# Order of the tail work on the Vector and Tensor engines, where the last group's token mixing overlaps the previous group's feed-forward results

A Trainium2 kernel in raw Bass, reviewed for correctness before it was run.

## The reference

~~~python
import numpy as np
import jax
import jax.numpy as jnp
def _softmax(x, axis=-1):
    return jax.nn.softmax(x, axis=axis)
def _gelu(x):
    return jax.nn.gelu(x, approximate=True)
def _silu(x):
    return jax.nn.silu(x)
def _sigmoid(x):
    return jax.nn.sigmoid(x)
def _layernorm(x, axis=-1, eps=1e-05):
    m = jnp.mean(x, axis=axis, keepdims=True)
    v = jnp.var(x, axis=axis, keepdims=True)
    return (x - m) / jnp.sqrt(v + eps)
def _scatter_add(tgt, idx, src, axis=0):
    return tgt.at[idx].add(src)
def _segment_sum(src, seg, n):
    return jax.ops.segment_sum(src, seg, n)
kernel_name = 'mk_vit_tower_d1_tok_img1024_r4_37e685'
def setup_inputs(seed: int=0):
    np.random.seed(seed)
    _w = jnp.asarray
    def _rec_inputs():
        import jax
        import jax.numpy as jnp
        _rk = jax.random.key(seed)
        x = -0.00016672 + 0.999947 * jax.random.normal(jax.random.fold_in(_rk, 1), (64, 3, 96, 96), jnp.float32)
        return x
    x = _rec_inputs()
    def _L0_tok_setup():
        import jax, jax.numpy as jnp
        import numpy as np
        PATCH = 16
        def _patchify(x, p):
            B, C, H, W = x.shape
            nh, nw = (H // p, W // p)
            x = x.reshape(B, C, nh, p, nw, p)
            x = x.transpose(0, 2, 4, 1, 3, 5)
            return x.reshape(B, nh * nw, C * p * p)
        key = jax.random.key(seed)
        k1, k2, k3, k4, k5 = jax.random.split(key, 5)
        B, C, H = (64, 3, 96)
        d_model = 256
        p = PATCH
        num_patches = (H // p) ** 2
        in_dim = p * p * C
        x = jax.random.normal(k1, (B, C, H, H), dtype=jnp.float32)
        bound = 1.0 / np.sqrt(in_dim)
        W = jax.random.uniform(k2, (d_model, in_dim), dtype=jnp.float32, minval=-bound, maxval=bound)
        b = jax.random.uniform(k3, (d_model,), dtype=jnp.float32, minval=-bound, maxval=bound)
        cls_token = jax.random.normal(k4, (1, 1, d_model), dtype=jnp.float32)
        pos_enc = jax.random.normal(k5, (1, num_patches + 1, d_model), dtype=jnp.float32)
        return {'x': x, 'W': W, 'b': b, 'cls_token': cls_token, 'pos_enc': pos_enc}
    _L0_tok_all = _L0_tok_setup()
    _L0_tok_in = {k: v for k, v in _L0_tok_all.items() if k in ('W', 'b', 'cls_token', 'pos_enc')}
    del _L0_tok_all
    def _L0_attn_setup():
        import jax, jax.numpy as jnp
        import numpy as np
        from jax import lax
        LN_EPS = 1e-05
        B, T, C = (4, 1024, 256)
        def _layernorm(x, w, b):
            mu = jnp.mean(x, axis=-1, keepdims=True)
            var = jnp.mean((x - mu) ** 2, axis=-1, keepdims=True)
            return (x - mu) * lax.rsqrt(var + LN_EPS) * w + b
        key = jax.random.key(seed)
        ks = jax.random.split(key, 12)
        s = 1.0 / np.sqrt(C)
        return {'x': jax.random.normal(ks[0], (B, T, C), dtype=jnp.float32), 'time_mix_k': jax.random.uniform(ks[1], (C,), dtype=jnp.float32), 'time_mix_v': jax.random.uniform(ks[2], (C,), dtype=jnp.float32), 'time_mix_r': jax.random.uniform(ks[3], (C,), dtype=jnp.float32), 'time_decay': jnp.zeros((C,), dtype=jnp.float32), 'time_first': jnp.zeros((C,), dtype=jnp.float32), 'Wk': jax.random.uniform(ks[4], (C, C), jnp.float32, -s, s), 'Wv': jax.random.uniform(ks[5], (C, C), jnp.float32, -s, s), 'Wr': jax.random.uniform(ks[6], (C, C), jnp.float32, -s, s), 'Wo': jax.random.uniform(ks[7], (C, C), jnp.float32, -s, s), 'ln_w': jnp.ones((C,), dtype=jnp.float32), 'ln_b': jnp.zeros((C,), dtype=jnp.float32)}
    _L0_attn_all = _L0_attn_setup()
    _L0_attn_in = {k: v for k, v in _L0_attn_all.items() if k in ('time_mix_k', 'time_mix_v', 'time_mix_r', 'time_decay', 'time_first', 'Wk', 'Wv', 'Wr', 'Wo', 'ln_w', 'ln_b')}
    del _L0_attn_all
    def _L0_ffn_setup():
        import jax, jax.numpy as jnp
        import numpy as np
        BLOCK = 16
        _GRID = jnp.array([0.0, 0.5, 1.0, 1.5, 2.0, 3.0, 4.0, 6.0], dtype=jnp.float32)
        _MID = jnp.array([0.25, 0.75, 1.25, 1.75, 2.5, 3.5, 5.0], dtype=jnp.float32)
        def fp4_quant_dequant(x):
            shape = x.shape
            xb = x.reshape(shape[:-1] + (shape[-1] // BLOCK, BLOCK))
            scale = jnp.max(jnp.abs(xb), axis=-1, keepdims=True) / 6.0
            scale = jnp.maximum(scale, jnp.float32(1e-12))
            xn = xb / scale
            idx = jnp.searchsorted(_MID, jnp.abs(xn))
            q = _GRID[idx] * jnp.sign(xn) * scale
            return q.reshape(shape)
        def fp4_linear(x, w):
            xq = fp4_quant_dequant(x)
            wq = fp4_quant_dequant(w)
            return jnp.einsum('bsk,nk->bsn', xq, wq)
        key = jax.random.key(seed)
        k1, k2, k3, k4 = jax.random.split(key, 4)
        H, I = (256, 704)
        x = jax.random.normal(k1, (4, 1024, H), dtype=jnp.float32)
        w_gate = jax.random.normal(k2, (I, H), dtype=jnp.float32) * 0.02
        w_up = jax.random.normal(k3, (I, H), dtype=jnp.float32) * 0.02
        w_down = jax.random.normal(k4, (H, I), dtype=jnp.float32) * 0.02
        return {'x': x, 'w_gate': w_gate, 'w_up': w_up, 'w_down': w_down}
    _L0_ffn_all = _L0_ffn_setup()
    _L0_ffn_in = {k: v for k, v in _L0_ffn_all.items() if k in ('w_gate', 'w_up', 'w_down')}
    del _L0_ffn_all
    return {'x': x, 'L0_tok_W': _L0_tok_in['W'], 'L0_tok_b': _L0_tok_in['b'], 'L0_tok_cls_token': _L0_tok_in['cls_token'], 'L0_tok_pos_enc': _L0_tok_in['pos_enc'], 'L0_attn_time_mix_k': _L0_attn_in['time_mix_k'], 'L0_attn_time_mix_v': _L0_attn_in['time_mix_v'], 'L0_attn_time_mix_r': _L0_attn_in['time_mix_r'], 'L0_attn_time_decay': _L0_attn_in['time_decay'], 'L0_attn_time_first': _L0_attn_in['time_first'], 'L0_attn_Wk': _L0_attn_in['Wk'], 'L0_attn_Wv': _L0_attn_in['Wv'], 'L0_attn_Wr': _L0_attn_in['Wr'], 'L0_attn_Wo': _L0_attn_in['Wo'], 'L0_attn_ln_w': _L0_attn_in['ln_w'], 'L0_attn_ln_b': _L0_attn_in['ln_b'], 'L0_ffn_w_gate': _L0_ffn_in['w_gate'], 'L0_ffn_w_up': _L0_ffn_in['w_up'], 'L0_ffn_w_down': _L0_ffn_in['w_down']}
def reference(x, L0_tok_W, L0_tok_b, L0_tok_cls_token, L0_tok_pos_enc, L0_attn_time_mix_k, L0_attn_time_mix_v, L0_attn_time_mix_r, L0_attn_time_decay, L0_attn_time_first, L0_attn_Wk, L0_attn_Wv, L0_attn_Wr, L0_attn_Wo, L0_attn_ln_w, L0_attn_ln_b, L0_ffn_w_gate, L0_ffn_w_up, L0_ffn_w_down):
    import jax
    import jax.numpy as jnp
    def _L0_tok_ref(x, W, b, cls_token, pos_enc):
        import jax, jax.numpy as jnp
        import numpy as np
        PATCH = 16
        def _patchify(x, p):
            B, C, H, W = x.shape
            nh, nw = (H // p, W // p)
            x = x.reshape(B, C, nh, p, nw, p)
            x = x.transpose(0, 2, 4, 1, 3, 5)
            return x.reshape(B, nh * nw, C * p * p)
        B = x.shape[0]
        patches = _patchify(x, PATCH)
        proj = jnp.einsum('bnf,df->bnd', patches, W) + b
        cls = jnp.broadcast_to(cls_token, (B, 1, cls_token.shape[-1]))
        out = jnp.concatenate([cls, proj], axis=1) + pos_enc
        return out
    def _L0_attn_ref(x, time_mix_k, time_mix_v, time_mix_r, time_decay, time_first, Wk, Wv, Wr, Wo, ln_w, ln_b):
        import jax, jax.numpy as jnp
        import numpy as np
        from jax import lax
        LN_EPS = 1e-05
        B, T, C = (4, 1024, 256)
        def _layernorm(x, w, b):
            mu = jnp.mean(x, axis=-1, keepdims=True)
            var = jnp.mean((x - mu) ** 2, axis=-1, keepdims=True)
            return (x - mu) * lax.rsqrt(var + LN_EPS) * w + b
        xt = _layernorm(x, ln_w, ln_b)
        x_prev = jnp.pad(xt[:, :-1], ((0, 0), (1, 0), (0, 0)))
        decay = jax.nn.sigmoid(time_decay)
        first = jnp.exp(time_first)
        mk, mv, mr = (time_mix_k, time_mix_v, time_mix_r)
        K = jnp.einsum('btc,dc->btd', xt * mk + x_prev * (1.0 - mk), Wk)
        V = jnp.einsum('btc,dc->btd', xt * mv + x_prev * (1.0 - mv), Wv)
        R = jax.nn.sigmoid(jnp.einsum('btc,dc->btd', xt * mr + x_prev * (1.0 - mr), Wr))
        def step(state, k_t):
            state = state * decay + k_t
            return (state, state)
        _, S = lax.scan(step, jnp.zeros((x.shape[0], K.shape[-1]), x.dtype), jnp.swapaxes(K, 0, 1))
        S = jnp.swapaxes(S, 0, 1)
        rwkv = (S * first + K) * V
        y = jnp.einsum('btc,dc->btd', R * rwkv, Wo)
        return x + y
    def _L0_ffn_ref(x, w_gate, w_up, w_down):
        import jax, jax.numpy as jnp
        import numpy as np
        BLOCK = 16
        _GRID = jnp.array([0.0, 0.5, 1.0, 1.5, 2.0, 3.0, 4.0, 6.0], dtype=jnp.float32)
        _MID = jnp.array([0.25, 0.75, 1.25, 1.75, 2.5, 3.5, 5.0], dtype=jnp.float32)
        def fp4_quant_dequant(x):
            shape = x.shape
            xb = x.reshape(shape[:-1] + (shape[-1] // BLOCK, BLOCK))
            scale = jnp.max(jnp.abs(xb), axis=-1, keepdims=True) / 6.0
            scale = jnp.maximum(scale, jnp.float32(1e-12))
            xn = xb / scale
            idx = jnp.searchsorted(_MID, jnp.abs(xn))
            q = _GRID[idx] * jnp.sign(xn) * scale
            return q.reshape(shape)
        def fp4_linear(x, w):
            xq = fp4_quant_dequant(x)
            wq = fp4_quant_dequant(w)
            return jnp.einsum('bsk,nk->bsn', xq, wq)
        gate = fp4_linear(x, w_gate)
        y = fp4_linear(x, w_up)
        h = jax.nn.silu(gate) * y
        return fp4_linear(h, w_down)
    h = _L0_tok_ref(x, L0_tok_W, L0_tok_b, L0_tok_cls_token, L0_tok_pos_enc)
    h = h + _L0_attn_ref(_layernorm(h, axis=-1), L0_attn_time_mix_k, L0_attn_time_mix_v, L0_attn_time_mix_r, L0_attn_time_decay, L0_attn_time_first, L0_attn_Wk, L0_attn_Wv, L0_attn_Wr, L0_attn_Wo, L0_attn_ln_w, L0_attn_ln_b)
    h = h + _L0_ffn_ref(_layernorm(h, axis=-1), L0_ffn_w_gate, L0_ffn_w_up, L0_ffn_w_down)
    return h
_drawn_inputs = setup_inputs
def setup_inputs(seed=0):
    import zlib
    import numpy as np
    out = dict(_drawn_inputs(seed))
    spreads = {'L0_attn_time_decay': (0.0, 0.8),
     'L0_attn_time_first': (0.0, 0.8),
     'L0_attn_ln_w': (1.0, 0.6),
     'L0_attn_ln_b': (0.0, 0.473)}
    factors = {'L0_tok_b': 3.014,
     'L0_attn_time_mix_r': 5.266,
     'L0_ffn_w_gate': 4.416,
     'L0_ffn_w_up': 4.414,
     'L0_ffn_w_down': 4.403}
    for name, (base, spread) in spreads.items():
        noise = np.random.default_rng([zlib.crc32(name.encode()), seed]).standard_normal(out[name].shape)
        drawn = base * np.exp(spread * noise) if base else spread * noise
        out[name] = jnp.asarray(drawn.astype(out[name].dtype))
    for name, factor in factors.items():
        out[name] = (out[name] * factor).astype(out[name].dtype)
    return out
~~~

## The kernel before

This version passed the check below.

Parts that the change does not touch are left out, as marked.

~~~python
from contextlib import ExitStack
import concourse.bass as bass
from concourse import mybir
F32 = mybir.dt.float32
I32 = mybir.dt.int32
BF16 = mybir.dt.bfloat16
F32R = mybir.dt.float32r
ALU = mybir.AluOpType
ACT = mybir.ActivationFunctionType
AX = mybir.AxisListType
P = 128
IMAGES, CH, SIDE, PATCH = 64, 3, 96, 16
NP = SIDE // PATCH
T = NP * NP + 1
C = 256
KC = C // P
FEAT = CH * PATCH * PATCH
FC = FEAT // P
INNER = 704
IC = -(-INNER // P)
IL = INNER - (IC - 1) * P
BLK = 16
XB, HB = C // BLK, INNER // BLK
GI = 17
GROUPS = -(-IMAGES // GI)
LAST = GROUPS - 1
GI_LAST = IMAGES - LAST * GI
GT = GI * T
GT_LAST = GI_LAST * T
HALF = -(-GI // 2) * T
TILES = -(-GT // P)
PIECES = [(0, 256), (256, 256), (512, 192)]
NPC = len(PIECES)
NU = 2 * IC - 1
W_PARTS = [(0, 3), (3, 6), (6, 9), (9, NU)]
W_WIDE = 3 * C
W_SPANS = [[(0, 0, 384, 0)], [(0, 384, 320, 0), (1, 640, 64, 320)], [(1, 0, 384, 0)], [(1, 384, 256, 0)]]
EPS = 1e-5
BELOW_ONE = 1.0 - 2.0 ** -22
MAGIC = float(2 ** 22)
B_BANKS, A_BANKS = 5, 3
GU_JOBS = 2 * KC * 2
DN_JOBS = 4
B_PRE = GU_JOBS + DN_JOBS
QUADS = [(0, 0), (1, 0), (0, 1), (1, 1)]
# ... lines 46 to 85 left out
A_JOBS, B_JOBS = len(a_order()), len(b_order(TILES))
assert A_JOBS % A_BANKS == 0 and B_JOBS % B_BANKS == 0
def build(nc, patches, patches_last, w_embed, vectors, w_mix, b, cls_token, pos_enc, w_gate, w_up, w_down, out):
    out_v = out.rearrange("i t c -> (i t) c")
    ctx = ExitStack()
    with ctx:
        def sb(name, shape, dt=F32):
            return ctx.enter_context(nc.sbuf_tensor(name, shape, dt))
        def sem(name):
            return ctx.enter_context(nc.semaphore(name))
# ... lines 96 to 149 left out
        banks = [ctx.enter_context(nc.psum_tensor(f"bank{i}", [P, 512], F32)) for i in range(8)]
# ... lines 151 to 203 left out
        HEAD_VECTOR = {0: (2,), 1: (3, 4)}
        HEAD_POOL = {1: (2, 3), 2: (4,), 3: (5,)}
        HEAD_TURNS = {2: (0,), 3: (1,), 4: (2, 3)}
        HEAD_RESTS = {3: (0, 1), 4: (2, 3)}
        CREDIT = TILES
        WQ_STEPS = 6
        WP_STEPS = 3
        XQ_STEPS = 7
        PAIRS = -(-TILES // 2)
        HQ_STEPS = 7
        KV_STEPS = 2
# ... lines 215 to 543 left out
        def _(dve):
# ... lines 545 to 602 left out
                grid(w, P, nb, w_sc[:, i, 0:nb], w, q_m[:, i % 2, 0:nb * BLK], s_wq, base)
            def weights_rest(part):
                copies = w_copies(part)
                before = KC * sum(len(w_copies(i)) for i in range(part))
                for k in range(KC):
                    bank, used = b_pre(KC * part + k)
                    dve.wait_ge(s_wt, before + (k + 1) * len(copies))
                    for i, (dst, src, w) in enumerate(copies):
                        ins = nc.vector.tensor_tensor(gu_t[1][:, k, dst:dst + w], banks[bank][:, src:src + w],
                                                      gu_t[0][:, k, dst:dst + w].bitcast(F32), ALU.subtract)
                        if i == len(copies) - 1:
                            ins.then_inc(free[bank], 1)
            def x_rest(grp, j):
                n = tile(grp, j)
                bank, used = b_bank(grp, "xt", j)
                dve.wait_ge(s_xdqt, grp * TILES + j + 1)
                nc.vector.tensor_tensor(x_dqt[1][:, j % 2, :, 0:n],
                                        banks[bank][:, 0:KC * P].rearrange("p (k n) -> p k n", k=KC)[:, :, 0:n],
                                        x_dqt[0][:, j % 2, :, 0:n].bitcast(F32), ALU.subtract).then_inc(free[bank], 1)
            def embed_stats(grp, j):
                n = tile(grp, j)
                bank, used = a_bank(grp, "em", j)
                dve.wait_ge(full[bank], used + 1)
                nc.vector.bn_stats(stats1[0:n, j, :], banks[bank][0:n, 0:C]).then_inc(s_bn1, 1)
                base = 3 * (grp * TILES + j)
                dve.wait_ge(s_bn1, base + 1)
                nc.vector.memset(mark[:, :], 0.0)
                nc.vector.bn_aggr(mv1[0:n, j, :], stats1[0:n, j, :]).then_inc(s_bn1, 1)
                dve.wait_ge(s_bn1, base + 2)
                nc.vector.scalar_tensor_tensor(var1[0:n, j, :], cst[0:n, 4:6], mv1[0:n, j, 1:2], cst[0:n, 6:8],
                                               ALU.mult, ALU.add).then_inc(s_bn1, 1)
            def mix(grp, hf):
                lo, hi = halves(grp)[hf]
                for i, m in enumerate((2, 0, 1)):
                    for k in range(KC):
                        dve.wait_ge(s_mix, grp * 12 + hf * 6 + i * KC + k + 1)
                        own = mixed[:, m, k, lo:hi].rearrange("p (i t) -> p i t", t=T)[:, :, 1:T]
                        prev = xt[:, k, lo:hi].rearrange("p (i t) -> p i t", t=T)[:, :, 0:T - 1]
                        nc.vector.scalar_tensor_tensor(own, prev, one_minus[:, m, k:k + 1], own,
                                                       ALU.mult, ALU.add).then_inc(s_mixed, 1)
            def kv(grp, i):
                d, hf = QUADS[i]
                lo, hi = halves(grp)[hf]
                kb, ku = a_bank(grp, "k", i)
                vb, vu = a_bank(grp, "v", i)
                rb, ru = a_bank(grp, "r", i)
                base = (grp * 4 + i) * KV_STEPS
                w = hi - lo
                K, V = banks[kb][:, 0:w], banks[vb][:, 0:w]
                dve.wait_ge(full[kb], ku + 1)
                nc.vector.tensor_tensor_scan(s_sb[:, 0:w], decay_t[:, d, 0:w], K, 0.0,
                                             ALU.mult, ALU.add).then_inc(s_kv, 1)
                dve.wait_ge(s_kv, base + 1)
                nc.vector.scalar_tensor_tensor(sk_sb[:, 0:w], s_sb[:, 0:w], first_e[:, d:d + 1], K,
                                               ALU.mult, ALU.add).then_inc(free[kb], 1)
                dve.wait_ge(free[kb], ku + 1)
                dve.wait_ge(full[vb], vu + 1)
                nc.vector.scalar_tensor_tensor(skv_sb[:, 0:w], sk_sb[:, 0:w], 0.5, V,
                                               ALU.mult, ALU.mult).then_inc(free[vb], 1)
                dve.wait_ge(free[vb], vu + 1)
                dve.wait_ge(free[rb], ru + 1)
                nc.vector.scalar_tensor_tensor(rkv[:, d, lo:hi], r_sb[:, d, lo:hi], 1.0, skv_sb[:, 0:w],
                                               ALU.add, ALU.mult).then_inc(s_kv, 1)
            def add_mixing(grp, j):
                n = tile(grp, j)
                bank, used = a_bank(grp, "wo", j)
                base = 3 * (grp * TILES + j)
                hb, hu_ = a_bank(grp, "em", j)
                dve.wait_ge(free[hb], hu_ + 1)
                if j == TILES - 1 and not is_first(grp):
                    rb, ru = b_bank(grp - 1, "dn", j)
                    dve.wait_ge(free[rb], ru + 1)
                dve.wait_ge(full[bank], used + 1)
                nc.vector.tensor_tensor(h2[0:n, j, :], banks[bank][0:n, 0:C], hu[0:n, j, :], ALU.add).then_inc(free[bank], 1)
                dve.wait_ge(free[bank], used + 1)
                nc.vector.bn_stats(stats3[0:n, j, :], h2[0:n, j, :]).then_inc(s_bn3, 1)
                dve.wait_ge(s_bn3, base + 1)
                nc.vector.memset(mark[:, :], 0.0)
                nc.vector.bn_aggr(mv3[0:n, j, :], stats3[0:n, j, :]).then_inc(s_bn3, 1)
                dve.wait_ge(s_bn3, base + 2)
                nc.vector.tensor_scalar(ln3[0:n, j, 0:1], mv3[0:n, j, 1:2], EPS, None, ALU.add).then_inc(s_bn3, 1)
            def x_quant(grp, pair):
                j0 = 2 * pair
                k = min(2, tiles(grp) - j0)
                n = P if k == 2 else tile(grp, j0)
                base = (grp * PAIRS + pair) * XQ_STEPS
                dve.wait_ge(s_u2, grp * TILES + j0 + k)
                before = max(j0 - 2, 0)
                if before or not is_first(grp):
                    dve.wait_ge(s_xdq, 2 * (grp * TILES + before))
                v, m = q_v[0:n, 0:k * C], x_m[0:n, pair % 2, 0:k * C]
                grid(u2[0:n, j0:j0 + k, :].rearrange("p j c -> p (j c)"), n, k * XB,
                     x_sc[0:n, j0:j0 + k, :].rearrange("p j b -> p (j b)"), v, m, s_xq, base)
                add_m(x_dq[0:n, j0:j0 + k, :].rearrange("p j c -> p (j c)"), v, m, s_xq, base)
            def hidden(grp, j):
                n = tile(grp, j)
                for p, (c0, cn) in enumerate(PIECES):
                    bank, used = b_bank(grp, "gu", j, p)
                    dve.wait_ge(s_silu, NPC * (grp * TILES + j) + p + 1)
                    nc.vector.tensor_tensor(hid[0:n, c0:c0 + cn], banks[bank][0:n, cn:2 * cn],
                                            silu[0:n, c0:c0 + cn], ALU.mult).then_inc(free[bank], 1)
                dve.wait_ge(free[bank], used + 1)
            def h_quant(grp, j):
                n = tile(grp, j)
                base = (grp * TILES + j) * HQ_STEPS
                v, m = q_v[0:n, 0:INNER], q_m[0:n, j % 2, 0:INNER]
                grid(hid[0:n, :], n, HB, h_sc[0:n, j, :], v, m, s_hq, base)
                add_m(h_dq[0:n, j % 2, :], v, m, s_hq, base)
            def last_dequant():
                j = tiles(LAST) - 1
                n = tile(LAST, j)
                base = 2 * (LAST * TILES + j)
                for half, (c0, c1) in enumerate(((0, 3 * P), (3 * P, INNER))):
                    out = h_dq[0:n, j % 2, c0:c1]
                    nc.vector.tensor_tensor(out, out, q_m[0:n, j % 2, c0:c1], ALU.subtract).then_inc(s_last, 1)
                    dve.wait_ge(s_last, half + 1)
                    if half == 0:
                        dve.wait_ge(s_hdq, base)
                    nc.vector.tensor_tensor(blocks(out), blocks(out),
                                            h_sc[0:n, j, c0 // BLK:c1 // BLK].unsqueeze(2).broadcast_to(
                                                [n, (c1 - c0) // BLK, BLK]), ALU.mult).then_inc(s_hdq, 1)
            def result(grp, j):
                n = tile(grp, j)
                bank, used = b_bank(grp, "dn", j)
                if j == 0:
                    dve.wait_ge(s_out, (grp + 1) * (16 * TILES))
                dve.wait_ge(full[bank], used + 1)
                nc.vector.tensor_tensor(res[0:n, j, :], banks[bank][0:n, 0:C], h2[0:n, j, :],
                                        ALU.add).then_inc(free[bank], 1)
            def phase(a, b, slots=TILES + 1):
                if b is not None:
                    x_quant(b, 1)
                    embed_stats(a, 1)
                for j in range(slots):
                    if b is not None and j < tiles(b):
                        hidden(b, j)
                        if j + 1 < tiles(b):
                            x_rest(b, j + 1)
                        if j == 1:
                            embed_stats(a, 3)
                        if j == 3:
                            mix(a, 1)
                            kv(a, 1)
                        if j == 4:
                            add_mixing(a, 0)
                            add_mixing(a, 1)
                        h_quant(b, j)
                    if j == 0:
                        embed_stats(a, 2)
                        if b is None:
                            embed_stats(a, 3)
                    if j == 1:
                        mix(a, 0)
                        if tiles(a) > 4:
                            embed_stats(a, 4)
                    if j == 3 and b is None:
                        kv(a, 1)
                        weight_quant(5)
                    if j == 4:
                        kv(a, 3)
                        embed_stats(a + 1, 0)
                    if j == 5:
                        add_mixing(a, 2)
                        add_mixing(a, 3)
                        x_rest(a, 0)
                    if b is not None and j == 2 and tiles(b) > 4:
                        x_quant(b, 2)
                    if j == 2:
                        kv(a, 0)
                    if b is not None and 1 <= j <= tiles(b):
                        result(b, j - 1)
                    if b is None and j == 2:
                        mix(a, 1)
                    if j == 3:
                        kv(a, 2)
                        if b is None:
                            add_mixing(a, 0)
                            add_mixing(a, 1)
                    if j == 4:
                        x_quant(a, 0)
                    if j == 5:
                        if tiles(a) > 4:
                            add_mixing(a, 4)
                    if b is None:
                        for i in HEAD_VECTOR.get(j, ()):
                            weight_quant(i)
                        for i in HEAD_RESTS.get(j, ()):
                            weights_rest(i)
            weight_quant(0)
            embed_stats(0, 0)
            embed_stats(0, 1)
            weight_quant(1)
            phase(0, None)
            with dve.Fori(0, LAST - 1) as g:
                phase(g + 1, g)
            phase(LAST, LAST - 1, TILES - 1)
            hidden(LAST - 1, TILES - 1)
            add_mixing(LAST, 0)
            add_mixing(LAST, 1)
            kv(LAST, 3)
            result(LAST - 1, TILES - 2)
            x_quant(LAST, 0)
            add_mixing(LAST, 2)
            add_mixing(LAST, 3)
            x_rest(LAST, 0)
            h_quant(LAST - 1, TILES - 1)
            hidden(LAST, 0)
            x_rest(LAST, 1)
            x_quant(LAST, 1)
            bank, used = b_bank(LAST - 1, "ht", TILES - 1, 1)
            dve.wait_ge(full[bank], used + 1)
            h_quant(LAST, 0)
            result(LAST - 1, TILES - 1)
            for j in range(1, tiles(LAST)):
                hidden(LAST, j)
                if j + 1 < tiles(LAST):
                    x_rest(LAST, j + 1)
                if j >= 2:
                    bank, used = b_bank(LAST, "ht", j - 2, 1)
                    dve.wait_ge(full[bank], used + 1)
                h_quant(LAST, j)
                if j >= 2:
                    result(LAST, j - 2)
            last_dequant()
            result(LAST, tiles(LAST) - 2)
            result(LAST, tiles(LAST) - 1)
        @block.tensor
        def _(pe):
            def take(job):
                bank, used = job
                if not (isinstance(used, int) and used == 0):
                    pe.wait_ge(free[bank], used)
                return banks[bank], full[bank]
            def embed(grp, j):
                n = tile(grp, j)
                if j == 0:
                    if is_first(grp):
                        pe.wait_ge(s_w, 16)
                    else:
                        pe.wait_ge(s_x, grp * 16)
                if is_first(grp):
                    pe.wait_ge(s_x0[j], 16)
                ps, done = take(a_bank(grp, "em", j))
                for c in range(FC):
                    nc.tensor.matmul(ps[0:n, 0:C], patch_t[:, c, j * P:j * P + n], w_t[:, c, :],
                                     start=(c == 0), stop=False)
                if is_first(grp) and j < 2:
                    pe.wait_ge(s_const, 14)
                    pe.wait_ge(s_pos, 6)
                    for part in range(3):
                        last = nc.tensor.matmul(ps[0:n, 0:C], onehot[0:T, j * P:j * P + n], pos_part[:, part, :],
                                                start=False, stop=(part == 2))
                    last.then_inc(done, 1)
                    return
                if is_first(grp) and j == 2:
                    pe.wait_ge(s_pos3, 48)
                nc.tensor.matmul(ps[0:n, 0:C], onehot[:, j * P:j * P + n], pos_rows[:, :],
                                 start=False, stop=True).then_inc(done, 1)
            def z_turn(grp, j):
                n = tile(grp, j)
                pe.wait_ge(s_z, grp * TILES + j + 1)
                ps, done = take(a_bank(grp, "zt", j))
                for k in range(KC):
                    last = nc.tensor.transpose(ps[:, k * P:k * P + n], z[0:n, j, k * P:(k + 1) * P], ident[0:n, 0:n])
                last.then_inc(done, 1)
            def project(grp, i):
                d, hf = QUADS[i]
                lo, hi = halves(grp)[hf]
                for n, (kind, m) in enumerate((("r", 2), ("k", 0), ("v", 1))):
                    pe.wait_ge(s_mixed, grp * 12 + hf * 6 + KC * (n + 1))
                    ps, done = take(a_bank(grp, kind, i))
                    for k in range(KC):
                        last = nc.tensor.matmul(ps[:, 0:hi - lo], att_t[:, m, k, d * P:(d + 1) * P],
                                                mixed[:, m, k, lo:hi], start=(k == 0), stop=(k == KC - 1))
                    last.then_inc(done, 1)
            def mix_out(grp, j):
                n = tile(grp, j)
                need = 2 if j * P + n <= halves(grp)[0][1] else 4
                pe.wait_ge(s_kv, (grp * 4 + need) * KV_STEPS)
                ps, done = take(a_bank(grp, "wo", j))
                for k in range(KC):
                    last = nc.tensor.matmul(ps[0:n, 0:C], rkv[:, k, j * P:j * P + n], att_t[:, 3, k, :],
                                            start=(k == 0), stop=(k == KC - 1))
                last.then_inc(done, 1)
            def x_turn(grp, j):
                n = tile(grp, j)
                pe.wait_ge(s_xdq, 2 * (grp * TILES + j + 1))
                ps, done = take(b_bank(grp, "xt", j))
                for k in range(KC):
                    last = nc.tensor.transpose(ps[:, k * P:k * P + n], x_dq[0:n, j, k * P:(k + 1) * P], ident[0:n, 0:n])
                last.then_inc(done, 1)
            def gate_up(grp, j):
                n = tile(grp, j)
                bank, used = b_bank(grp, "xt", j)
                pe.wait_ge(free[bank], used + 1)
                for p, (c0, cn) in enumerate(PIECES):
                    ps, done = take(b_bank(grp, "gu", j, p))
                    turns = [(k, a, w) for k in range(KC) for a, w in ((0, 0), (0, 1), (1, 0))]
                    for k, a, w in turns:
                        last = nc.tensor.matmul(ps[0:n, 0:2 * cn], x_dqt[a][:, j % 2, k, 0:n],
                                                gu_t[w][:, k, 2 * c0:2 * (c0 + cn)],
                                                start=(k == a == w == 0), stop=((k, a) == (KC - 1, 1)))
                    last.then_inc(done, 1)
            def h_turn(grp, j):
                n = tile(grp, j)
                last_tile = is_last(grp) and j == tiles(grp) - 1
                for half in range(2):
                    if last_tile:
                        pe.wait_ge(s_hdq, 2 * (grp * TILES + j) + half + 1)
                    elif half == 0:
                        pe.wait_ge(s_hdq, 2 * (grp * TILES + j + 1))
                    ps, done = take(b_bank(grp, "ht", j, half))
                    for k in range(3):
                        c = 3 * half + k
                        rows = IL if c == IC - 1 else P
                        last = nc.tensor.transpose(ps[0:rows, k * P:k * P + n], h_dq[0:n, j % 2, c * P:c * P + rows],
                                                   ident[0:n, 0:n])
                    last.then_inc(done, 1)
            def down(grp, j):
                n = tile(grp, j)
                for half in range(2):
                    bank, used = b_bank(grp, "ht", j, half)
                    pe.wait_ge(free[bank], used + 1)
                ps, done = take(b_bank(grp, "dn", j))
                for c in range(IC):
                    rows = IL if c == IC - 1 else P
                    last = nc.tensor.matmul(ps[0:n, 0:C], h_dqt[0:rows, j % 2, c, 0:n], dn_t[0:rows, c, :],
                                            start=(c == 0), stop=(c == IC - 1))
                last.then_inc(done, 1)
            def weights_turn(part):
                if part == len(W_PARTS):
                    pe.wait_ge(s_wp, (part + KC) * WP_STEPS)
                    for n, (c0, c1) in enumerate(((0, 2), (2, 4), (4, 5), (5, 6))):
                        ps, done = take(b_pre(GU_JOBS + n))
                        for c in range(c0, c1):
                            rows = IL if c == IC - 1 else P
                            for d in range(KC):
                                last = nc.tensor.transpose(ps[0:rows, (c - c0) * C + d * P:(c - c0) * C + (d + 1) * P],
                                                           dn_nat[:, d, c * P:c * P + rows], ident[:, :])
                        last.then_inc(done, 1)
                    return
                pe.wait_ge(s_wp, (part + 1) * WP_STEPS)
                i0, i1 = W_PARTS[part]
                for k in range(KC):
                    ps, done = take(b_pre(KC * part + k))
                    for i in range(i0, i1):
                        last = nc.tensor.transpose(ps[:, (i - i0) * P:(i - i0 + 1) * P],
                                                   gu_nat[:, i, k * P:(k + 1) * P], ident[:, :])
                    last.then_inc(done, 1)
            def phase(a, b, slots=TILES + 1):
                for j in range(slots):
                    if b is not None and j < tiles(b):
                        gate_up(b, j)
                        if j + 1 < tiles(b):
                            x_turn(b, j + 1)
                    if j == 1:
                        z_turn(a, 0)
                        embed(a, 3)
                    if j == 2:
                        z_turn(a, 3)
                    if j == 5:
                        mix_out(a, 2)
                    if b is not None and 1 <= j <= tiles(b):
                        h_turn(b, j - 1)
                    if j == 0:
                        embed(a, 2)
                    if j == 2:
                        if tiles(a) > 4:
                            z_turn(a, 4)
                        if b is None:
                            pe.wait_ge(s_att, 16)
                        project(a, 0)
                    if j == 3:
                        project(a, 1)
                    if j == 4 and b is not None:
                        mix_out(a, 0)
                        mix_out(a, 1)
                    if j == 5:
                        mix_out(a, 3)
                    if b is not None and 1 <= j <= tiles(b):
                        down(b, j - 1)
                    if j == 1:
                        z_turn(a, 1)
                        z_turn(a, 2)
                        if tiles(a) > 4:
                            embed(a, 4)
                    if j == 3:
                        project(a, 2)
                        if b is None:
                            mix_out(a, 0)
                            mix_out(a, 1)
                    if j == 4:
                        project(a, 3)
                        embed(a + 1, 0)
                    if j == 5:
                        if tiles(a) > 4:
                            mix_out(a, 4)
                        if b is None:
                            weights_turn(4)
                        x_turn(a, 0)
                        embed(a + 1, 1)
                    if b is None:
                        for i in HEAD_TURNS.get(j, ()):
                            weights_turn(i)
            embed(0, 0)
            embed(0, 1)
            phase(0, None)
            with pe.Fori(0, LAST - 1) as g:
                phase(g + 1, g)
            phase(LAST, LAST - 1, TILES - 1)
            gate_up(LAST - 1, TILES - 1)
            h_turn(LAST - 1, TILES - 2)
            mix_out(LAST, 0)
            mix_out(LAST, 1)
            project(LAST, 3)
            down(LAST - 1, TILES - 2)
            mix_out(LAST, 2)
            mix_out(LAST, 3)
            x_turn(LAST, 0)
            gate_up(LAST, 0)
            x_turn(LAST, 1)
            h_turn(LAST - 1, TILES - 1)
            down(LAST - 1, TILES - 1)
            for j in range(1, tiles(LAST) + 2):
                if j < tiles(LAST):
                    gate_up(LAST, j)
                if j + 1 < tiles(LAST):
                    x_turn(LAST, j + 1)
                if j >= 2:
                    h_turn(LAST, j - 2)
                    down(LAST, j - 2)
def _layout(inputs):
    import numpy as np
    def on_contraction(w):
        return w.T.reshape(-1, P, w.shape[0]).transpose(1, 0, 2)
    x = inputs["x"].reshape(IMAGES, CH, NP, PATCH, NP, PATCH).transpose(1, 3, 5, 0, 2, 4)
    x = x.reshape(FC, P, IMAGES, NP * NP)
    patches = np.zeros((P, FC, IMAGES, T), x.dtype)
    patches[:, :, :, 1:] = x.transpose(1, 0, 2, 3)
    whole = patches[:, :, :LAST * GI].reshape(P, FC, LAST, GT).transpose(2, 0, 1, 3)
    att = {n: inputs["L0_attn_" + n] for n in ("time_mix_k", "time_mix_v", "time_mix_r", "ln_w", "ln_b",
                                               "time_decay", "time_first", "Wk", "Wv", "Wr", "Wo")}
    return {
        "patches": whole,
        "patches_last": patches[:, :, LAST * GI:].reshape(P, FC, GT_LAST),
        "w_embed": on_contraction(inputs["L0_tok_W"]),
        "vectors": np.stack([v.reshape(KC, P) for v in list(att.values())[:7]]).transpose(2, 0, 1),
        "w_mix": np.stack([on_contraction(w) for w in list(att.values())[7:]], axis=1),
        "b": inputs["L0_tok_b"], "cls_token": inputs["L0_tok_cls_token"], "pos_enc": inputs["L0_tok_pos_enc"],
        "w_gate": inputs["L0_ffn_w_gate"], "w_up": inputs["L0_ffn_w_up"], "w_down": inputs["L0_ffn_w_down"],
    }
def kernel(**inputs):
    import numpy as _np
    import concourse.bacc as _bacc
    from concourse import mybir as _mybir
    from concourse.bass_utils import run_bass_kernel_spmd as _run
    nc = _bacc.Bacc("TRN2", target_bir_lowering=False, num_devices=1)
    arrays, args = {}, []
    for name, a in _layout({k: _np.asarray(v) for k, v in inputs.items()}).items():
        a = _np.ascontiguousarray(a)
        arrays[f"in_{name}"] = a
        args.append(nc.dram_tensor(f"in_{name}", a.shape, _mybir.dt.from_np(a.dtype), kind="ExternalInput").ap())
    out = nc.dram_tensor("out", (64, 37, 256), _mybir.dt.float32, kind="ExternalOutput").ap()
    build(nc, *args, out)
    r = _run(nc, [arrays], core_ids=[0])
    return r.results[0]["out"]
~~~

## The change

In the drain after the main loop, the last group's mixing outputs should reach the feed-forward quantiser sooner. The Tensor engine therefore issues `mix_out(LAST, 2)` and `mix_out(LAST, 3)` before the previous group's `down(LAST - 1, TILES - 2)`. The Vector engine runs `x_quant(LAST, 0)` and `add_mixing(LAST, 2)` before it collects that down projection with `result(LAST - 1, TILES - 2)`. The result is still taken before `add_mixing(LAST, 3)` replaces the same rows of `h2`.

~~~diff
--- before.py
+++ after.py
@@ -799,11 +799,11 @@
             hidden(LAST - 1, TILES - 1)
             add_mixing(LAST, 0)
             add_mixing(LAST, 1)
             kv(LAST, 3)
-            result(LAST - 1, TILES - 2)
             x_quant(LAST, 0)
             add_mixing(LAST, 2)
+            result(LAST - 1, TILES - 2)
             add_mixing(LAST, 3)
             x_rest(LAST, 0)
             h_quant(LAST - 1, TILES - 1)
             hidden(LAST, 0)
@@ -1014,11 +1014,11 @@
             h_turn(LAST - 1, TILES - 2)
             mix_out(LAST, 0)
             mix_out(LAST, 1)
             project(LAST, 3)
-            down(LAST - 1, TILES - 2)
             mix_out(LAST, 2)
             mix_out(LAST, 3)
+            down(LAST - 1, TILES - 2)
             x_turn(LAST, 0)
             gate_up(LAST, 0)
             x_turn(LAST, 1)
             h_turn(LAST - 1, TILES - 1)
~~~

## The check

The check is the build for the chip, then a run in the instruction-level simulator with its race detector on. The run must end, and the outputs must be finite and agree with the reference within bounds. The ways it can end:

A. it passes
B. a data race: two accesses to the same memory (SBUF, PSUM or DRAM) that nothing orders, a PSUM bank conflict among them
C. a semaphore race: a wait that different increments can meet, or an increment or clear that is not ordered with a wait and can change what the wait sees
D. deadlock or hang: instructions wait on each other for ever, whether the build finds the cycle, the simulator stops, or the run times out
E. NaN or inf turns up in an output or on the way
F. wrong values: finite, but they differ from the reference by more than the check allows
G. a read of memory that was never written or still holds another tile's data, or an access out of bounds
H. the build refuses the kernel: no space, an operand or instruction that the hardware rules do not allow, or a check of the builder such as low-precision accumulation
I. the chip stops the program with an error

## The review, before the run

Sizes: TILES = 5, LAST = 3, GT_LAST = 13·37 = 481, so the last group has 4 tiles and its tile 3 has 97 rows. The moved call is `result(2, 3)`, and the moved matmuls are `down(2, 3)`.

**PSUM job order: safe.** `mix_out` takes A banks and `down` takes B banks. Within each family the Tensor engine's job order is unchanged: wo0, wo1, r3, k3, v3, wo2, wo3 for A, and gu4×3, ht3×2, dn3, xt0, gu0×3, xt1 for B. The counts in `full[bank]` and `free[bank]` therefore keep their meaning.

**Deadlock: none found.**
- `mix_out(3, 2)` ends at row 384, past the first half, so it needs all four `kv` calls. `kv(LAST, 3)` still precedes the moved `result` on the Vector engine, and `project(LAST, 3)` precedes `mix_out` on the Tensor engine.
- `add_mixing(LAST, 2)` needs wo2, which is now issued before `down`.
- `result(2, 3)` needs dn3. With five B banks, dn3 reuses the bank of gu4's first piece, which `hidden(LAST - 1, TILES - 1)` freed earlier.
- `x_turn(LAST, 1)` reuses dn3's bank. `result` frees that bank before `x_rest(LAST, 0)`, so there is no cycle.
- `x_quant(LAST, 0)` waits for `s_u2` ≥ 17 and `s_xdq` ≥ 30. Both concern earlier work, though the producers' code is not shown. A small risk remains there.

**Semaphores.** `s_bn3`, `s_kv` and `s_xq` are incremented in the same order as before. The `s_out` wait in `result` applies only at j = 0.

**h2: the doubtful buffer.** `result(2, 3)` reads `h2[0:n, j, :]` with n = 128, j = 3. `add_mixing(3, 3)` writes `h2[0:n, j, :]` with n = 97, j = 3. Program order is right, so the arithmetic should be right too. The question is what orders the write after the read has completed.

- Before the change, `x_quant(LAST, 0)` and `add_mixing(LAST, 2)` stood between the two. `add_mixing` waits on its own later increments, for example `dve.wait_ge(s_bn3, base + 2)`. Those waits imply that the earlier `result` has finished.
- After the change the two are adjacent. `add_mixing(LAST, 3)` first waits on `free[hb]` for its embed bank, which was freed long before. It then waits on `full[bank]` for wo3.
- The Tensor engine now signals wo3 before it issues `down(2, 3)`. That signal therefore cannot imply that `result(2, 3)` has run at all.
- `result` increments `free` of dn3's bank, but no Vector instruction waits for it before the overwrite.

The kernel already treats this adjacency as a hazard. In the steady loop `result(b, 4)` stands directly before `add_mixing(a, 4)`. There `add_mixing` carries `if j == TILES - 1 and not is_first(grp):` with `dve.wait_ge(free[rb], ru + 1)`. That is the Vector engine waiting for its own `result`, and its only use is to protect `h2`. The guard covers j = 4, but the new adjacency is at j = 3, where the condition is false.

The same-engine reuses of `s_sb`, `sk_sb`, `skv_sb` and `mark`, also visible, all have a completed wait between the old access and the new one. The Trainium skill's "VectorE: DVE Perf Modes" page says the pipeline drain is not a visibility fence between Vector operations. It measures read-after-write, though, so in-order hardware may tolerate this write-after-read. A detector that wants completion would not.

**Other memory: safe.** `res[:, 3]` and the dn3 bank keep their producers and consumers. `q_v` and `x_m` are not touched by `result`. Shapes, dtypes and allocations do not change, so build refusal, NaN and unwritten reads are improbable.

Least trusted place: `result(LAST - 1, TILES - 2)` directly before `add_mixing(LAST, 3)`, over `h2[0:97, 3, :]`.

Chances: A 24%, B 64%, C 2%, D 6%, E 0.5%, F 2%, G 0.5%, H 0.5%, I 0.5%.

Forecast: B

## The result

The version failed with a data race.

~~~text
RaceCondition: Single-core race (core 0)
WRITE(h2) without proper synchronization with prior op READ(h2) which is DVE instruction #584, but this WRITE is only synchronized with DVE instructions through #582.
Prior Instruction I-2350 : DVE TensorTensor wait:S[bank_full3]>=23 out=[dt.float32@res_set+768:[[1280, 128], [1, 256]]] in=[dt.float32@bank3_set:[[512, 128], [1, 256]], dt.float32@h2_set+768:[[1280, 128], [1, 256]]] op=AluOpType.add  update:S[bank_free3]++1
Current Instruction I-2353 : DVE TensorTensor wait:S[bank_full7]>=35 out=[dt.float32@h2_set+768:[[1280, 97], [1, 256]]] in=[dt.float32@bank7_set:[[512, 97], [1, 256]], dt.float32@hu_set+768:[[1280, 97], [1, 256]]] op=AluOpType.add  update:S[bank_free7]++1
~~~

## The repair

A later version passed the same check. Against the failing version:

~~~diff
--- before.py
+++ after.py
@@ -797,18 +797,20 @@
                 phase(g + 1, g)
             phase(LAST, LAST - 1, TILES - 1)
             hidden(LAST - 1, TILES - 1)
             add_mixing(LAST, 0)
             add_mixing(LAST, 1)
             kv(LAST, 3)
             x_quant(LAST, 0)
             add_mixing(LAST, 2)
             result(LAST - 1, TILES - 2)
+            bank, used = b_bank(LAST - 1, "dn", TILES - 2)
+            dve.wait_ge(free[bank], used + 1)
             add_mixing(LAST, 3)
             x_rest(LAST, 0)
             h_quant(LAST - 1, TILES - 1)
             hidden(LAST, 0)
             x_rest(LAST, 1)
             x_quant(LAST, 1)
             bank, used = b_bank(LAST - 1, "ht", TILES - 1, 1)
             dve.wait_ge(full[bank], used + 1)
             h_quant(LAST, 0)
~~~

## Why

**The fault.** The change puts `result(LAST - 1, TILES - 2)` directly before `add_mixing(LAST, 3)` on the Vector engine. Both use tile slot 3 of `h2`. `result` reads `h2[0:n, j, :]` as the residual of group 2. `add_mixing` overwrites the same slot with the mixing output of group 3. GI_LAST is 13, so GT_LAST is 481 and the last tile has 481 − 384 = 97 rows.

The message shows this pair. I-2350 adds `bank3_set` and `h2_set+768` over 128 rows into `res_set+768`. I-2353 adds `bank7_set` and `hu_set+768` into `h2_set+768` over 97 rows. The offset 768 is 3 · 256, which is slot 3.

**What should have ordered them.** `add_mixing(LAST, 3)` has two waits before its write.
- `dve.wait_ge(free[hb], hu_ + 1)` concerns the embedding bank of that tile, freed earlier.
- `dve.wait_ge(full[bank], used + 1)` is the printed `S[bank_full7]>=35`. It shows that the mixing matmul is done and says nothing of `result`.

The third wait, on the bank of the down projection, sits under `if j == TILES - 1 and not is_first(grp):`. TILES is 5, so it applies at j = 4 only. `result` does raise `bank_free3`, but the Vector engine does not wait on that increment before the write.

**The numbers in the message.** The last wait on the Vector engine's own work before `result` is `dve.wait_ge(s_bn3, base + 2)` in `add_mixing(LAST, 2)`. There base is 3 · (3 · 5 + 2) = 51, so it waits for 53, the increment of `bn_aggr`. After it come the `tensor_scalar` that raises the count to 54, then `result`. If the checker numbers only these operations, `bn_aggr` is #582, `tensor_scalar` #583 and `result` #584. That matches "only synchronized with DVE instructions through #582". The numbering is inferred, since the message ties only #584 to a printed operation.

**Why the earlier version passed.** There `x_quant(LAST, 0)` and `add_mixing(LAST, 2)` stood between the two. The waits of `add_mixing` on its own later increments (`free[bank]`, then `s_bn3`) came after `result` in the queue. As `through #582` suggests, the checker credits a wait with all Vector instructions up to the one it observes, so `result` was covered. Nothing in the code stated that dependency.

**The repair.** Two lines are added between the calls:

`bank, used = b_bank(LAST - 1, "dn", TILES - 2)`
`dve.wait_ge(free[bank], used + 1)`

The printed full wait is 23, which is `used + 1`, so `used` is 22 and the new wait is for `bank_free3` at 23. `result` itself makes that increment, on completion. The write to `h2` then starts only after the read has ended. This is a true ordering of the two accesses. It is also the same form as the existing guard at j = 4.

Both lines belong to the cure. Rebinding `bank` and `used` does no harm, because they are assigned again before their next use in the tail. The repaired version keeps the new order on both engines, so the moved `down(LAST - 1, TILES - 2)` on the Tensor engine was not at fault by itself.

**Not settled.** Whether the failing version would have given right values is not run. No timing is shown that tells whether the reordering helps.

## On a chip

Harm on a chip is not shown. The Trainium skill's "VectorE: DVE Perf Modes" page reports stale reads when a Vector operation reads what the one before it wrote with no semaphore between them, but this is a write after a read, which it does not measure in that way. If the write did overtake the read, rows 0 to 96 of the group-2 result in slot 3 could be wrong.

## The review in hindsight

The review forecast B and named the exact pair, `result(2, 3)` before `add_mixing(3, 3)` over `h2[0:97, 3, :]`. The deciding step was to list the waits of `add_mixing` and compare the two cases: "The guard covers j = 4, but the new adjacency is at j = 3, where the condition is false." It also saw that the waits of the old intervening calls had been ordering the read.

One step is true but was not needed for the forecast. The review says "The Tensor engine now signals wo3 before it issues `down(2, 3)`. That signal therefore cannot imply that `result(2, 3)` has run at all." The completion of `down` lets `result` start and does not show that it has finished. With the old Tensor order, `down` before wo3 would not by itself have given that ordering either. The repair agrees with this: it leaves the moved Tensor lines in place and adds only a Vector wait.

## What to carry to other kernels

When a call is moved in raw semaphore code, list the waits it used to have after it and ask which later overwrite relied on them. A wait inside an unrelated operation may have been ordering a read of a reused buffer without saying so. Where a guard applies to one index only, check whether the move creates the same adjacency at another index. Program order on one engine did not satisfy this checker for a write after a read; a wait on the reader's own completion increment did.
